# First-pass issue order of a fused four-layer graph kernel: the default scheduler in place of a manual PE and DVE schedule, and a later request for the layer-2 result tile

A Trainium2 kernel in Tile, reviewed for correctness before it was run.

## The reference

~~~python
import numpy as np
import jax
import jax.numpy as jnp
def _softmax(x, axis=-1):
    return jax.nn.softmax(x, axis=axis)
def _gelu(x):
    return jax.nn.gelu(x, approximate=True)
def _silu(x):
    return jax.nn.silu(x)
def _sigmoid(x):
    return jax.nn.sigmoid(x)
def _layernorm(x, axis=-1, eps=1e-5):
    m = jnp.mean(x, axis=axis, keepdims=True)
    v = jnp.var(x, axis=axis, keepdims=True)
    return (x - m) / jnp.sqrt(v + eps)
def _scatter_add(tgt, idx, src, axis=0):
    return tgt.at[idx].add(src)
def _segment_sum(src, seg, n):
    return jax.ops.segment_sum(src, seg, n)
kernel_name = 'mk_adj_preln_d4_adj_256_7b1ac9'
def setup_inputs(seed: int = 0):
    np.random.seed(seed)
    _w = jnp.asarray
    def _rec_inputs():
        import jax
        import jax.numpy as jnp
        _gk = jax.random.key(seed)
        x = -0.0001546 + 1 * jax.random.normal(jax.random.fold_in(_gk, 1), (128, 128, 256), jnp.float32)
        _a = jax.random.bernoulli(jax.random.fold_in(_gk, 2), 0.125, (128, 128))
        _a = jnp.logical_or(_a, jnp.swapaxes(_a, -1, -2))
        _a = jnp.logical_or(_a, jnp.eye(128, dtype=bool))
        _af = _a.astype(jnp.float32)
        _af = _af * jax.random.uniform(jax.random.fold_in(_gk, 3), (128, 128), jnp.float32, 0.05, 0.999927)
        adj = _af
        return x, adj
    x, adj = _rec_inputs()
    def _L0_gnn_setup():
        import jax, jax.numpy as jnp
        import numpy as np
        B, N, D = (4096, 128, 256)
        key = jax.random.key(seed)
        ks = jax.random.split(key, 6)
        return {'label': jax.random.normal(ks[0], (B, N, D), dtype=jnp.float32), 'adj_in': jax.random.uniform(ks[1], (N, N), dtype=jnp.float32), 'adj_out': jax.random.uniform(ks[2], (N, N), dtype=jnp.float32), 'edge_bias': jnp.zeros((N, D), dtype=jnp.float32), 'gate_weight': jax.random.normal(ks[3], (D, 1), dtype=jnp.float32) * (6.0 / (D + 1)) ** 0.5, 'bias_gate': jnp.zeros((N, 1), dtype=jnp.float32), 'out_edge_bias': jnp.zeros((N, D), dtype=jnp.float32), 'out_gate_weight': jax.random.normal(ks[4], (D, 1), dtype=jnp.float32) * (6.0 / (D + 1)) ** 0.5, 'out_bias_gate': jnp.zeros((N, 1), dtype=jnp.float32), 'loop_gate': jax.random.normal(ks[5], (D, 1), dtype=jnp.float32) * (6.0 / (D + 1)) ** 0.5}
    _L0_gnn_all = _L0_gnn_setup()
    _L0_gnn_in = {k: v for k, v in _L0_gnn_all.items() if k in ('edge_bias', 'gate_weight', 'bias_gate', 'out_edge_bias', 'out_gate_weight', 'out_bias_gate', 'loop_gate', )}
    del _L0_gnn_all
    def _L1_gnn_setup():
        import jax, jax.numpy as jnp
        import numpy as np
        NEG = -1e+30
        key = jax.random.key(seed)
        ks = jax.random.split(key, 4)
        B, T, C = (4, 4096, 256)
        x = jax.random.normal(ks[0], (B, T, C), dtype=jnp.float32)
        adj_mask = jax.random.normal(ks[1], (T, T), dtype=jnp.float32)
        Wqkv = jax.random.normal(ks[2], (C, 3 * C), dtype=jnp.float32) * (1.0 / np.sqrt(C))
        Wo = jax.random.normal(ks[3], (C, C), dtype=jnp.float32) * (1.0 / np.sqrt(C))
        return {'x': x, 'adj_mask': adj_mask, 'Wqkv': Wqkv, 'Wo': Wo}
    _L1_gnn_all = _L1_gnn_setup()
    _L1_gnn_in = {k: v for k, v in _L1_gnn_all.items() if k in ('Wqkv', 'Wo', )}
    del _L1_gnn_all
    def _L2_gnn_setup():
        import jax, jax.numpy as jnp
        import numpy as np
        N = 4096
        NFEAT, NHID, NCLASS = (256, 512, 256)
        B = 4
        def _slconv(x, adj, S, W):
            support = jnp.einsum('bnf,fh->bnh', x, W)
            weighting = adj * S
            return jnp.einsum('nm,bmh->bnh', weighting, support)
        key = jax.random.key(seed)
        ks = jax.random.split(key, 6)
        x = jax.random.normal(ks[0], (B, N, NFEAT), dtype=jnp.float32)
        adj = jax.random.uniform(ks[1], (N, N), dtype=jnp.float32)
        S = jnp.ones((N, N), dtype=jnp.float32)
        W1 = jax.random.normal(ks[2], (NFEAT, NHID), dtype=jnp.float32) / np.sqrt(NFEAT)
        W2 = jax.random.normal(ks[3], (NHID, 2 * NHID), dtype=jnp.float32) / np.sqrt(NHID)
        W3 = jax.random.normal(ks[4], (2 * NHID, NCLASS), dtype=jnp.float32) / np.sqrt(2 * NHID)
        return {'x': x, 'adj': adj, 'S': S, 'W1': W1, 'W2': W2, 'W3': W3}
    _L2_gnn_all = _L2_gnn_setup()
    _L2_gnn_in = {k: v for k, v in _L2_gnn_all.items() if k in ('W1', 'W2', 'W3', )}
    del _L2_gnn_all
    def _L3_gnn_setup():
        import jax, jax.numpy as jnp
        import numpy as np
        EPS = 1e-05
        def _batchnorm(x, gamma, beta):
            mu = jnp.mean(x, axis=0)
            var = jnp.var(x, axis=0)
            return (x - mu) * jax.lax.rsqrt(var + EPS) * gamma + beta
        key = jax.random.key(seed)
        ks = jax.random.split(key, 4)
        b, n, d, h, o = (32, 2048, 256, 512, 256)
        features = jax.random.normal(ks[0], (b, n, d), dtype=jnp.float32)
        A = jax.random.uniform(ks[1], (n, n), dtype=jnp.float32)
        lim1 = float(np.sqrt(6.0 / (d + h)))
        W1 = jax.random.uniform(ks[2], (h, d), minval=-lim1, maxval=lim1, dtype=jnp.float32)
        b1 = jnp.zeros((h,), jnp.float32)
        lim2 = float(np.sqrt(6.0 / (h + o)))
        W2 = jax.random.uniform(ks[3], (o, h), minval=-lim2, maxval=lim2, dtype=jnp.float32)
        b2 = jnp.zeros((o,), jnp.float32)
        g1 = jnp.ones((h,), jnp.float32)
        be1 = jnp.zeros((h,), jnp.float32)
        g2 = jnp.ones((o,), jnp.float32)
        be2 = jnp.zeros((o,), jnp.float32)
        return {'features': features, 'A': A, 'W1': W1, 'b1': b1, 'g1': g1, 'be1': be1, 'W2': W2, 'b2': b2, 'g2': g2, 'be2': be2}
    _L3_gnn_all = _L3_gnn_setup()
    _L3_gnn_in = {k: v for k, v in _L3_gnn_all.items() if k in ('W1', 'b1', 'g1', 'be1', 'W2', 'b2', 'g2', 'be2', )}
    del _L3_gnn_all
    return {
        "x": x,
        "adj": adj,
        "L0_gnn_edge_bias": _L0_gnn_in["edge_bias"],
        "L0_gnn_gate_weight": _L0_gnn_in["gate_weight"],
        "L0_gnn_bias_gate": _L0_gnn_in["bias_gate"],
        "L0_gnn_out_edge_bias": _L0_gnn_in["out_edge_bias"],
        "L0_gnn_out_gate_weight": _L0_gnn_in["out_gate_weight"],
        "L0_gnn_out_bias_gate": _L0_gnn_in["out_bias_gate"],
        "L0_gnn_loop_gate": _L0_gnn_in["loop_gate"],
        "L1_gnn_Wqkv": _L1_gnn_in["Wqkv"],
        "L1_gnn_Wo": _L1_gnn_in["Wo"],
        "L2_gnn_W1": _L2_gnn_in["W1"],
        "L2_gnn_W2": _L2_gnn_in["W2"],
        "L2_gnn_W3": _L2_gnn_in["W3"],
        "L3_gnn_W1": _L3_gnn_in["W1"],
        "L3_gnn_b1": _L3_gnn_in["b1"],
        "L3_gnn_g1": _L3_gnn_in["g1"],
        "L3_gnn_be1": _L3_gnn_in["be1"],
        "L3_gnn_W2": _L3_gnn_in["W2"],
        "L3_gnn_b2": _L3_gnn_in["b2"],
        "L3_gnn_g2": _L3_gnn_in["g2"],
        "L3_gnn_be2": _L3_gnn_in["be2"],
    }
def reference(x, adj, L0_gnn_edge_bias, L0_gnn_gate_weight, L0_gnn_bias_gate, L0_gnn_out_edge_bias, L0_gnn_out_gate_weight, L0_gnn_out_bias_gate, L0_gnn_loop_gate, L1_gnn_Wqkv, L1_gnn_Wo, L2_gnn_W1, L2_gnn_W2, L2_gnn_W3, L3_gnn_W1, L3_gnn_b1, L3_gnn_g1, L3_gnn_be1, L3_gnn_W2, L3_gnn_b2, L3_gnn_g2, L3_gnn_be2):
    import jax
    import jax.numpy as jnp
    def _L0_gnn_ref(label, adj_in, adj_out, edge_bias, gate_weight, bias_gate, out_edge_bias, out_gate_weight, out_bias_gate, loop_gate):
        import jax, jax.numpy as jnp
        import numpy as np
        B, N, D = (4096, 128, 256)
        h = label
        origin = jax.lax.stop_gradient(jnp.where(adj_in <= 0, adj_in, 1.0))
        h_in = jnp.einsum('mn,bnd->bmd', origin * adj_in, h)
        in_gate = jnp.einsum('bnd,do->bno', h, gate_weight) + bias_gate
        msg_in = (h_in + edge_bias) * jax.nn.sigmoid(in_gate)
        h_out = jnp.einsum('mn,bnd->bmd', origin.T * adj_out, h)
        out_gate = jnp.einsum('bnd,do->bno', h, out_gate_weight) + out_bias_gate
        msg_out = (h_out + out_edge_bias) * jax.nn.sigmoid(out_gate)
        lp_gate = jnp.einsum('bnd,do->bno', h, loop_gate)
        msg_loop = h * jax.nn.sigmoid(lp_gate)
        return jax.nn.relu(msg_in + msg_out + msg_loop)
    def _L1_gnn_ref(x, adj_mask, Wqkv, Wo):
        import jax, jax.numpy as jnp
        import numpy as np
        NEG = -1e+30
        B, T, C = x.shape
        qkv = x @ Wqkv
        q, k, v = jnp.split(qkv, 3, axis=-1)
        scale = 1.0 / jnp.sqrt(jnp.asarray(C, dtype=x.dtype))
        scores = jnp.einsum('btd,bsd->bts', q, k) * scale + adj_mask
        causal = jnp.tril(jnp.ones((T, T), dtype=bool))
        scores = jnp.where(causal, scores, NEG)
        attn = jax.nn.softmax(scores, axis=-1)
        y = jnp.einsum('bts,bsd->btd', attn, v)
        return y @ Wo
    def _L2_gnn_ref(x, adj, S, W1, W2, W3):
        import jax, jax.numpy as jnp
        import numpy as np
        N = 4096
        NFEAT, NHID, NCLASS = (256, 512, 256)
        B = 4
        def _slconv(x, adj, S, W):
            support = jnp.einsum('bnf,fh->bnh', x, W)
            weighting = adj * S
            return jnp.einsum('nm,bmh->bnh', weighting, support)
        h = jax.nn.relu(_slconv(x, adj, S, W1))
        h = jax.nn.relu(_slconv(h, adj, S, W2))
        return _slconv(h, adj, S, W3)
    def _L3_gnn_ref(features, A, W1, b1, g1, be1, W2, b2, g2, be2):
        import jax, jax.numpy as jnp
        import numpy as np
        EPS = 1e-05
        def _batchnorm(x, gamma, beta):
            mu = jnp.mean(x, axis=0)
            var = jnp.var(x, axis=0)
            return (x - mu) * jax.lax.rsqrt(var + EPS) * gamma + beta
        b, n, d = features.shape
        A_norm = A + jnp.eye(n, dtype=A.dtype)
        deg = jnp.sum(A_norm, axis=0) + jnp.sum(A_norm, axis=1) - jnp.diagonal(A_norm)
        dinv = jax.lax.rsqrt(deg)
        A_hat = A_norm * dinv[:, None] * dinv[None, :]
        agg = jnp.einsum('nm,bmd->bnd', A_hat, features)
        x = agg.reshape(-1, d)
        h = jax.nn.relu(_batchnorm(x @ W1.T + b1, g1, be1))
        out = h @ W2.T + b2
        out = _batchnorm(out, g2, be2)
        return out.reshape(b, n, -1)
    h = jnp.maximum(_layernorm(x, axis=-1), 0.0)
    x = x + _L0_gnn_ref(h, adj, adj, L0_gnn_edge_bias, L0_gnn_gate_weight, L0_gnn_bias_gate, L0_gnn_out_edge_bias, L0_gnn_out_gate_weight, L0_gnn_out_bias_gate, L0_gnn_loop_gate)
    h = jnp.maximum(_layernorm(x, axis=-1), 0.0)
    x = x + _L1_gnn_ref(h, adj, L1_gnn_Wqkv, L1_gnn_Wo)
    h = jnp.maximum(_layernorm(x, axis=-1), 0.0)
    x = x + _L2_gnn_ref(h, adj, adj, L2_gnn_W1, L2_gnn_W2, L2_gnn_W3)
    h = jnp.maximum(_layernorm(x, axis=-1), 0.0)
    x = x + _L3_gnn_ref(h, adj, L3_gnn_W1, L3_gnn_b1, L3_gnn_g1, L3_gnn_be1, L3_gnn_W2, L3_gnn_b2, L3_gnn_g2, L3_gnn_be2)
    return x
~~~

## The kernel before

This version deadlocked:

~~~text
DeadlockException: Deadlock detected!
Tile x_4_1201 (needed by I-1202, InstDMACopy from kernel.py::78) is waiting for a slot of tag 'x' of pool 'xin' (bufs=4); all of that tag's slots are held by x_0_79, x_1_123, x_2_127, x_3_713.
Tile u_0_563 (needed by I-572, InstTensorTensor from kernel.py::475) is waiting for a slot of tag 'um' of pool 'work' (bufs=1); all of that tag's slots are held by m_1_546.
If the tiles on a line above must be live at the same time, raise bufs= for their tag or give some of them another tag.
  line 733, in kernel: with _tile.TileContext(nc) as tc:
~~~

~~~python
from contextlib import ExitStack
import concourse.bass as bass
import concourse.tile as tile
from concourse import mybir
from concourse.masks import make_identity
from concourse._compat import with_exitstack
FP = mybir.dt.float32
AF = mybir.ActivationFunctionType
ALU = mybir.AluOpType
AX = mybir.AxisListType
PSUM = bass.MemoryType.PSUM
DRAM = bass.MemoryType.DRAM
P = 128
LN_EPS = 1e-5
BN_EPS = 1e-5
NEG = -1e30
@with_exitstack
def kernel_body(
    ctx: ExitStack,
    tc: tile.TileContext,
    x: bass.AP,
    adj: bass.AP,
    edge_bias: bass.AP,
    gate_weight: bass.AP,
    bias_gate: bass.AP,
    out_edge_bias: bass.AP,
    out_gate_weight: bass.AP,
    out_bias_gate: bass.AP,
    loop_gate: bass.AP,
    Wqkv: bass.AP,
    Wo: bass.AP,
    W1: bass.AP,
    W2: bass.AP,
    W3: bass.AP,
    bW1: bass.AP,
    b1: bass.AP,
    g1: bass.AP,
    be1: bass.AP,
    bW2: bass.AP,
    b2: bass.AP,
    g2: bass.AP,
    be2: bass.AP,
    out: bass.AP,
):
    nc = tc.nc
    B, N, D = x.shape
    G = 4
    NG = B // G
    T = G * N
    DC = D // P
    H1 = W1.shape[1]
    HC1 = H1 // P
    H2 = W2.shape[1]
    HC2 = H2 // P
    F1 = bW1.shape[0]
    FC = F1 // P
    assert N == P and T == 512 and D == 256 and H1 == 512 and B % G == 0
    const = ctx.enter_context(tc.tile_pool(name="const", bufs=1))
    scratch = ctx.enter_context(tc.tile_pool(name="scratch", bufs=1, space=DRAM))
    psum = ctx.enter_context(tc.tile_pool(name="psum", bufs=8, space=PSUM))
    def bank(shape, name):
        return psum.tile(shape, FP, tag="bank", name=name)
    def rows(w):
        return w.rearrange("(c p) f -> p c f", p=P)
    ident = const.tile([P, P], FP, name="ident")
    make_identity(nc, ident)
    adj_sb = const.tile([P, P], FP, name="adj_sb")
    nc.sync.dma_start(adj_sb, adj)
    zs = ExitStack()
    zp = zs.enter_context(tc.tile_pool(name="zp", bufs=2, side="right"))
    ZT = {}
    passA = ExitStack()
    weights = passA.enter_context(tc.tile_pool(name="weights", bufs=1))
    xin = passA.enter_context(tc.tile_pool(name="xin", bufs=4))
    X = {}
    def load_x(g):
        X[g] = xin.tile([P, G, D], FP, tag="x", name=f"x_{g}")
        nc.sync.dma_start(X[g], x[g * G : (g + 1) * G].rearrange("b n d -> n b d"))
    load_x(0)
    w1 = weights.tile([P, DC, H1], FP, name="w1")
    w2 = weights.tile([P, HC1, H2], FP, name="w2")
    w3 = weights.tile([P, HC2, D], FP, name="w3")
    eb = weights.tile([P, D], FP, name="eb")
    oeb = weights.tile([P, D], FP, name="oeb")
    gw = weights.tile([P, 3, D], FP, name="gw")
    gb = const.tile([P, 3], FP, name="gb")
    nhalf = const.tile([P, 8], FP, name="nhalf")
    adjT = const.tile([P, P], FP, name="adjT")
    ain = const.tile([P, P], FP, name="ain")
    aout = const.tile([P, P], FP, name="aout")
    maskb = const.tile([P, P], FP, name="maskb")
    a2T = const.tile([P, P], FP, name="a2T")
    ahT = const.tile([P, P], FP, name="ahT")
    m_qk = weights.tile([P, DC, D], FP, name="m_qk")
    w_vo = weights.tile([P, DC, D], FP, name="w_vo")
    bw1T = weights.tile([P, DC, F1], FP, name="bw1T")
    NV = 3 * FC + 3 * DC
    vecs = const.tile([P, NV], FP, name="vecs")
    stats1 = const.tile([P, FC, NG, 6], FP, name="stats1")
    stats2 = const.tile([P, DC, NG, 6], FP, name="stats2")
    nc.gpsimd.memset(nhalf, -0.5)
    nc.gpsimd.memset(gb, 0.0)
    for i, v in enumerate((gate_weight, out_gate_weight, loop_gate)):
        nc.scalar.dma_start(
            gw[:, i, :], bass.AP(tensor=v.tensor, offset=v.offset, ap=[[0, P], [1, D]])
        )
    nc.scalar.dma_start(gb[:, 0:1], bias_gate)
    nc.scalar.dma_start(gb[:, 1:2], out_bias_gate)
    w = passA.enter_context(tc.tile_pool(name="work", bufs=2))
    small = passA.enter_context(tc.tile_pool(name="small", bufs=4))
    wide1 = w.tile([P, HC2 * T], FP, tag="h2T", name="wide1", bufs=1)
    wide2 = w.tile([P, 3 * HC2 * T // 4], FP, tag="h2s", name="wide2", bufs=1)
    taken = {}
    def part_of(tile_, *shape):
        n = 1
        for k in shape:
            n *= k
        at = taken.get(id(tile_), 0)
        taken[id(tile_)] = at + n
        flat = tile_[:, at : at + n]
        return flat.rearrange("p (a b) -> p a b", a=shape[0]) if len(shape) == 2 else flat
    wqkv, wT = part_of(wide2, DC, 3 * D), part_of(wide2, 3 * DC, D)
    wo = part_of(wide1, DC, D)
    bw1, bw2, bw2t = part_of(wide1, FC, D), part_of(wide1, DC, F1), part_of(wide1, FC, D)
    an, anT, dscr, f = (part_of(wide1, P) for _ in range(4))
    pos = dscr
    vrow = small.tile([NV, P], FP, name="vrow", bufs=1)
    deg = small.tile([P, 4], FP, name="deg", bufs=1)
    dinv = small.tile([P, 1], FP, name="dinv", bufs=1)
    nc.sync.dma_start(wqkv, rows(Wqkv))
    nc.sync.dma_start(wo, rows(Wo))
    nc.sync.dma_start(eb, edge_bias)
    nc.sync.dma_start(oeb, out_edge_bias)
    load_x(1)
    nc.sync.dma_start(w1, rows(W1))
    nc.sync.dma_start(w2, rows(W2))
    load_x(2)
    nc.sync.dma_start(w3, rows(W3))
    nc.sync.dma_start(bw1, rows(bW1))
    nc.sync.dma_start(bw2, rows(bW2))
    at = 0
    for v in (b1, g1, be1, b2, g2, be2):
        k = v.shape[0] // P
        nc.sync.dma_start(vrow[at : at + k, :], v.rearrange("(c p) -> c p", p=P))
        at += k
    def inv_sqrt(dst, src, eps):
        if eps:
            nc.vector.tensor_scalar(dst, src, eps, None, ALU.add)
            src = dst
        nc.gpsimd.tensor_tensor(dst, src, nhalf[:, : dst.shape[1]], ALU.pow)
    def quarters(a):
        k, t = a.shape[1] // 2, a.shape[2] // 2
        return a[:, :k, :t], a[:, k:, :t], a[:, :k, t:], a[:, k:, t:]
    def set_of(b, extra):
        b11, b21, b12, b22 = quarters(b)
        return b11, b21, b22, extra[:, 2], extra[:, 0], extra[:, 1], b12
    def seven_of(b, name, extra=None):
        b11, b21, b12, b22 = quarters(b)
        if extra is None:
            extra = weights.tile([P, 3, b.shape[1] // 2, b.shape[2] // 2], FP, name=f"{name}_s")
        operands = set_of(b, extra)
        t4n, t1, t2 = operands[3:6]
        nc.gpsimd.tensor_tensor(t1, b12, b11, ALU.subtract)
        nc.gpsimd.tensor_tensor(t2, b22, t1, ALU.subtract)
        nc.gpsimd.tensor_tensor(t4n, b21, t2, ALU.subtract)
        nc.gpsimd.tensor_tensor(b12, b22, b12, ALU.subtract)
        return operands
    BW2T = scratch.tile([P, FC, D], FP, name="BW2T")
    BW2S = scratch.tile([P, 3, FC // 2, D // 2], FP, name="BW2S")
    bw2s = bw1[:, :3, :].rearrange("p a (b c) -> p a b c", b=FC // 2)
    def turned(dst, src, nr, name):
        ncol = src.shape[-1] // P
        for c in range(ncol):
            pt = bank([P, nr, P], f"{name}_{c}")
            for r in range(nr):
                nc.tensor.transpose(pt[:, r, :], src[:, r, c * P : (c + 1) * P], ident)
            nc.scalar.copy(dst[:, c, :].rearrange("p (r q) -> p r q", r=nr), pt)
    pa = bank([P, P], "pa")
    nc.tensor.transpose(pa, adj_sb, ident)
    nc.vector.tensor_copy(adjT, pa)
    for dst, src in ((ain, adj_sb), (aout, adjT)):
        nc.vector.tensor_scalar(pos, src, 0.0, None, ALU.is_gt)
        nc.vector.scalar_tensor_tensor(f, src, 0.0, pos, ALU.min, ALU.add)
        nc.vector.tensor_tensor(dst, f, adj_sb, ALU.mult)
    SETS = {}
    def prepare():
        turned(wT, wqkv, DC, "wqkvT")
        for dst, l0, right, name in (
            (m_qk, 0, wT[:, DC : 2 * DC, :], "pqk"),
            (w_vo, 2 * DC, wo, "pvo"),
        ):
            for i in range(DC):
                pw = bank([P, D], f"{name}_{i}")
                for j in range(DC):
                    nc.tensor.matmul(
                        pw, wT[:, l0 + j, i * P : (i + 1) * P], right[:, j, :],
                        start=(j == 0), stop=(j == DC - 1),
                    )
                nc.scalar.copy(dst[:, i, :], pw)
        yield
        nc.gpsimd.affine_select(
            out=maskb, in_=adj_sb, compare_op=ALU.is_ge, fill=NEG, base=0,
            pattern=[[-1, P]], channel_multiplier=1,
        )
        SETS["q"], SETS["v"] = seven_of(m_qk, "m_qk"), seven_of(w_vo, "w_vo")
        yield
        nc.vector.tensor_tensor(a2T, adjT, adjT, ALU.mult)
        SETS["1"] = seven_of(w1, "w1")
        yield
        SETS["2"] = seven_of(w2, "w2")
        SETS["3"] = seven_of(w3, "w3")
        yield
        turned(bw1T, bw1, FC, "bw1T")
        turned(bw2t, bw2, DC, "bw2T")
        seven_of(bw2t, "bw2t", bw2s)
        nc.sync.dma_start(BW2S, bw2s)
        nc.sync.dma_start(BW2T, bw2t)
        yield
        nc.vector.tensor_tensor(an, adj_sb, ident, ALU.add)
        nc.vector.tensor_tensor(anT, adjT, ident, ALU.add)
        nc.vector.tensor_reduce(deg[:, 0:1], anT, AX.X, ALU.add)
        nc.vector.tensor_reduce(deg[:, 1:2], an, AX.X, ALU.add)
        nc.vector.scalar_tensor_tensor(
            dscr, an, 1.0, ident, ALU.mult, ALU.mult, accum_out=deg[:, 2:3]
        )
        nc.vector.tensor_tensor(deg[:, 3:4], deg[:, 0:1], deg[:, 1:2], ALU.add)
        nc.vector.tensor_tensor(deg[:, 3:4], deg[:, 3:4], deg[:, 2:3], ALU.subtract)
        inv_sqrt(dinv, deg[:, 3:4], 0.0)
        nc.vector.tensor_scalar(an, an, dinv, None, ALU.mult)
        ph = bank([P, P], "ph")
        nc.tensor.transpose(ph, an, ident)
        nc.vector.tensor_scalar(ahT, ph, dinv, None, ALU.mult)
        pv = bank([P, NV], "pv")
        nc.tensor.transpose(pv, vrow, ident[:NV, :NV])
        nc.vector.tensor_copy(vecs, pv)
        yield
        SETS["b"] = seven_of(bw1T, "bw1T")
    o1 = 3 * FC
    b1_c, g1_c, be1_c = (vecs[:, i * FC : (i + 1) * FC] for i in range(3))
    b2_c, g2_c, be2_c = (vecs[:, o1 + i * DC : o1 + (i + 1) * DC] for i in range(3))
    LAST = NG - 1
    Z = [scratch.tile([P, FC, T], FP, name=f"z_{g}") for g in range(NG)]
    X3 = [scratch.tile([P, G, D], FP, name=f"x3_{g}") for g in range(NG)]
    def norm(g, layer):
        xt = X[g]
        st = small.tile([P, G, 6], FP, tag="st", name=f"st{layer}_{g}")
        mv = small.tile([P, G, 2], FP, tag="mv", name=f"mv{layer}_{g}")
        for b in range(G):
            nc.vector.bn_stats(st[:, b, :], xt[:, b, :])
        for b in range(G):
            nc.vector.bn_aggr(mv[:, b, :], st[:, b, :])
        rs = small.tile([P, G], FP, tag="rs", name=f"rs{layer}_{g}")
        nc.gpsimd.tensor_scalar(rs, mv[:, :, 1], LN_EPS, None, ALU.add)
        nc.gpsimd.tensor_tensor(rs, rs, nhalf[:, :G], ALU.pow)
        sh = small.tile([P, G], FP, tag="sh", name=f"sh{layer}_{g}")
        nc.gpsimd.tensor_scalar(sh, mv[:, :, 0], -1.0, None, ALU.mult)
        nc.gpsimd.tensor_tensor(sh, sh, rs, ALU.mult)
        h = w.tile([P, G, D], FP, tag="h", name=f"h{layer}_{g}", bufs=3)
        for b in range(G):
            nc.scalar.activation(
                h[:, b, :], xt[:, b, :], AF.Relu, bias=sh[:, b : b + 1], scale=rs[:, b : b + 1]
            )
        return h
    def mixed(dst, src, aT, name, evict):
        for c in range(src.shape[-1] // P):
            pm = bank([P, G, P], f"{name}_{c}")
            for b in range(G):
                nc.tensor.matmul(
                    pm[:, b, :], src[:, b, c * P : (c + 1) * P], aT, start=True, stop=True
                )
            evict(dst[:, c, :], pm.rearrange("p b n -> p (b n)"))
    def sums(engine, a, extra, s3=None):
        a11, a12, a21, a22 = a
        s3 = a21 if s3 is None else s3
        s1, s2, s4 = (extra[:, i] for i in range(3))
        engine.tensor_tensor(s1, a21, a22, ALU.add)
        engine.tensor_tensor(s2, s1, a11, ALU.subtract)
        engine.tensor_tensor(s4, a12, s2, ALU.subtract)
        engine.tensor_tensor(s3, a11, a21, ALU.subtract)
        return a11, a12, s4, a22, s1, s2, s3
    def quarters_t(aT):
        return quarters(aT)
    def rows_by_half(a_r, b_r, wide):
        def product(r, pb, first):
            nk = a_r[r].shape[1]
            for rr in range(2):
                for c in range(nk):
                    nc.tensor.matmul(
                        pb[:, rr, :], a_r[r][:, c, rr * P : (rr + 1) * P], b_r[r][:, c, :wide],
                        start=(first and rr == 0 and c == 0), stop=(c == nk - 1),
                        skip_group_check=True,
                    )
        return product
    def columns_by_half(a_r, b_r, j0):
        def product(r, pb, first):
            nk = a_r[r].shape[1]
            for jj in range(2):
                at = (j0 + jj) * P
                for c in range(nk):
                    nc.tensor.matmul(
                        pb[:, jj, :], b_r[r][:, c, at : at + P], a_r[r][:, c, :],
                        start=(first and jj == 0 and c == 0), stop=(c == nk - 1),
                        skip_group_check=True,
                    )
        return product
    def seven(product, put, shape, name, pool=None):
        def kept(pb, i):
            t = (pool or w).tile(shape, FP, tag="kept", name=f"{name}_t{i}", bufs=6)
            nc.scalar.copy(t, pb)
            return t
        px = bank(shape, f"{name}_x")
        product(0, px, True)
        t1 = kept(px, 1)
        yield
        py = bank(shape, f"{name}_y")
        product(1, py, True)
        put((0, 0), py, t1)
        yield
        pz = bank(shape, f"{name}_z")
        product(4, pz, True)
        t5 = kept(pz, 5)
        yield
        product(5, px, False)
        t2 = kept(px, 2)
        yield
        product(2, pz, False)
        put((0, 1), pz, t2)
        yield
        product(6, px, False)
        put((1, 1), px, t5)
        yield
        product(3, px, False)
        put((1, 0), px, None)
        yield
    def layer0(g):
        xt = X[g]
        h = norm(g, 0)
        yield
        gl = small.tile([P, G, 3], FP, tag="gl", name=f"gl_{g}")
        gs = w.tile([P, D], FP, tag="gs", name=f"gs_{g}", bufs=1)
        for b in range(G):
            for i in range(3):
                nc.vector.scalar_tensor_tensor(
                    gs, h[:, b, :], 1.0, gw[:, i, :], ALU.mult, ALU.mult,
                    accum_out=gl[:, b, i : i + 1],
                )
            if b == 1:
                yield
        nc.vector.tensor_tensor(gl, gl, gb[:, None, :].to_broadcast([P, G, 3]), ALU.add)
        gt = small.tile([P, G, 3], FP, tag="gt", name=f"gt_{g}")
        nc.scalar.activation(gt, gl, AF.Sigmoid)
        yield
        um = w.tile([P, 2, G, D], FP, tag="um", name=f"m_{g}", bufs=1)
        bias = um[:, 0]
        cmb, cmbT = (
            um[:, 1, 2 * k : 2 * k + 2, :].rearrange("p a (b n) -> p (a b) n", n=P) for k in range(2)
        )
        for b in range(G):
            nc.scalar.activation(bias[:, b, :], eb, AF.Copy, scale=gt[:, b, 0:1])
            nc.scalar.activation(cmb[:, b, :], ain, AF.Copy, scale=gt[:, b, 0:1])
            nc.vector.scalar_tensor_tensor(
                cmb[:, b, :], aout, gt[:, b, 1:2], cmb[:, b, :], ALU.mult, ALU.add
            )
            nc.vector.scalar_tensor_tensor(
                cmb[:, b, :], ident, gt[:, b, 2:3], cmb[:, b, :], ALU.mult, ALU.add
            )
        yield
        for b in range(G):
            nc.vector.scalar_tensor_tensor(
                bias[:, b, :], oeb, gt[:, b, 1:2], bias[:, b, :], ALU.mult, ALU.add
            )
        pc = bank([P, G, P], f"pc_{g}")
        for b in range(G):
            nc.tensor.transpose(pc[:, b, :], cmb[:, b, :], ident)
        nc.vector.tensor_copy(cmbT, pc)
        yield
        for q in range(G // 2):
            pm = bank([P, 2, D], f"pm_{g}_{q}")
            for r in range(2):
                b = 2 * q + r
                nc.tensor.matmul(pm[:, r, :], cmbT[:, b, :], h[:, b, :], start=True, stop=True)
            half = slice(2 * q, 2 * q + 2)
            nc.vector.tensor_tensor(bias[:, half, :], pm, bias[:, half, :], ALU.add)
        yield
        nc.vector.scalar_tensor_tensor(xt, bias, 0.0, xt, ALU.max, ALU.add)
        yield
    def layer1(g):
        xt = X[g]
        h = norm(g, 1)
        yield
        hT = w.tile([P, DC, T], FP, tag="dT", name=f"hT_{g}", bufs=2)
        for c in range(DC):
            pt = bank([P, G, P], f"pt_{g}_{c}")
            for b in range(G):
                nc.tensor.transpose(pt[:, b, :], h[:, b, c * P : (c + 1) * P], ident)
            evict = nc.vector.tensor_copy if c else nc.scalar.copy
            evict(hT[:, c, :], pt.rearrange("p b n -> p (b n)"))
        ex = w.tile([P, 4, 1, T // 2], FP, tag="ex", name=f"hs_{g}", bufs=2)
        hs = sums(nc.vector, quarters_t(hT), ex, ex[:, 3])
        yield
        qv = w.tile([P, 2, DC, 2, D], FP, tag="qv", name=f"qv_{g}", bufs=1)
        def product(r, pb, first):
            nc.tensor.matmul(
                pb[:, 0, :], SETS["q"][r][:, 0, :], hs[r][:, 0, :],
                start=first, stop=True, skip_group_check=True,
            )
            for rr in range(2):
                nc.tensor.matmul(
                    pb[:, 1, rr * P : (rr + 1) * P], hs[r][:, 0, rr * P : (rr + 1) * P],
                    SETS["v"][r][:, 0, :], start=False, stop=True, skip_group_check=True,
                )
        def put(ij, pb, other):
            dst = qv[:, ij[0], ij[1]]
            if other is None:
                nc.scalar.copy(dst, pb)
            else:
                nc.vector.tensor_tensor(dst, pb, other, ALU.add)
        yield from seven(product, put, [P, 2, D], f"pqv_{g}")
        def v_of(b):
            return qv[:, b // 2, :, 1, (b % 2) * P : (b % 2 + 1) * P]
        ps = bank([P, G, P], f"ps_{g}")
        for b in range(G):
            for c in range(DC):
                nc.tensor.matmul(
                    ps[:, b, :], qv[:, b // 2, c, 0, (b % 2) * P : (b % 2 + 1) * P],
                    hT[:, c, b * P : (b + 1) * P],
                    start=(c == 0), stop=(c == DC - 1),
                )
        p = w.tile([P, G, P], FP, tag="p", name=f"p_{g}", bufs=1)
        nc.vector.scalar_tensor_tensor(
            p, ps, 1.0 / D**0.5, maskb[:, None, :].to_broadcast([P, G, P]), ALU.mult, ALU.add
        )
        nmax = small.tile([P, G], FP, tag="nmax", name=f"nmax_{g}")
        nc.vector.tensor_reduce(nmax, p, AX.X, ALU.max, negate=True)
        psumr = small.tile([P, G], FP, tag="psumr", name=f"psumr_{g}")
        for b in range(G):
            nc.scalar.activation(
                p[:, b, :], p[:, b, :], AF.Exp, bias=nmax[:, b : b + 1],
                accum_out=psumr[:, b : b + 1],
            )
        rsum = small.tile([P, G], FP, tag="rsum", name=f"rsum_{g}")
        nc.vector.reciprocal(rsum, psumr)
        yield
        pp = bank([P, G, P], f"pp_{g}")
        for b in range(G):
            nc.tensor.transpose(pp[:, b, :], p[:, b, :], ident)
        pT = w.tile([P, G, P], FP, tag="pT", name=f"pT_{g}", bufs=1)
        nc.vector.tensor_copy(pT, pp)
        yield
        for q in range(G // 2):
            py = bank([P, 2, D], f"py_{g}_{q}")
            for r in range(2):
                b = 2 * q + r
                nc.tensor.matmul(py[:, r, :], pT[:, b, :], v_of(b), start=True, stop=True)
            for r in range(2):
                b = 2 * q + r
                nc.vector.scalar_tensor_tensor(
                    xt[:, b, :], py[:, r, :], rsum[:, b : b + 1], xt[:, b, :], ALU.mult, ALU.add
                )
        yield
        h = norm(g, 2)
        yield
        mT = w.tile([P, DC, T], FP, tag="dT", name=f"mT_{g}", bufs=2)
        mixed(mT, h, a2T, f"pm2_{g}", nc.scalar.copy)
        ex = w.tile([P, 3, 1, T // 2], FP, tag="ex", name=f"ms_{g}", bufs=2)
        ms = sums(nc.vector, quarters_t(mT), ex)
        yield
        u = w.tile([P, G, H1], FP, tag="um", name=f"u_{g}", bufs=1)
        def put(ij, pb, other):
            i, j = ij
            dst = u[:, 2 * i : 2 * i + 2, j * H1 // 2 : (j + 1) * H1 // 2]
            if other is None:
                nc.scalar.activation(dst, pb, AF.Relu)
            else:
                nc.vector.tensor_tensor(dst, pb, other, ALU.add)
                nc.scalar.activation(dst, dst, AF.Relu)
        yield from seven(
            rows_by_half(ms, SETS["1"], H1 // 2), put, [P, 2, H1 // 2], f"pu_{g}"
        )
        uT = w.tile([P, HC1, T], FP, tag="uT", name=f"uT_{g}", bufs=1)
        mixed(uT, u, a2T, f"pmu_{g}", nc.vector.tensor_copy)
        ex = w.tile([P, 3, HC1 // 2, T // 2], FP, tag="us", name=f"us_{g}", bufs=1)
        US[g] = sums(nc.vector, quarters_t(uT), ex)
        yield
    def layer2(g):
        xt, us = X[g], US[g]
        h2T = w.tile([P, HC2, T], FP, tag="h2T", name=f"h2T_{g}", bufs=1)
        a11, a12, a21, a22 = quarters_t(h2T)
        ex = w.tile([P, 3, HC2 // 2, T // 2], FP, tag="h2s", name=f"h2s_{g}", bufs=1)
        h2s = (a11, a12, ex[:, 2], a22, ex[:, 0], ex[:, 1], a21)
        def wide(q):
            def put(ij, pb, other):
                i, j = ij
                j = j * HC2 // 2 + 2 * q
                dst = h2T[:, j : j + 2, i * T // 2 : (i + 1) * T // 2]
                if other is None:
                    nc.scalar.activation(dst, pb, AF.Relu)
                    mine = slice(2 * q, 2 * q + 2)
                    sums(
                        nc.vector,
                        [a[:, mine] for a in (a11, a12, a21, a22)], ex[:, :, mine],
                    )
                else:
                    nc.vector.tensor_tensor(dst, pb, other, ALU.add)
                    nc.scalar.activation(dst, dst, AF.Relu)
            return seven(
                columns_by_half(us, SETS["2"], 2 * q), put, [P, 2, T // 2], f"p2_{g}_{q}"
            )
        s = w.tile([P, G, D], FP, tag="qv", name=f"s_{g}", bufs=1)
        def put_s(ij, pb, other):
            i, j = ij
            dst = s[:, 2 * i : 2 * i + 2, j * P : (j + 1) * P]
            if other is None:
                nc.scalar.copy(dst, pb)
            else:
                nc.vector.tensor_tensor(dst, pb, other, ALU.add)
        yield from wide(0)
        late = wide(1)
        for _ in range(6):
            yield next(late)
        third = seven(rows_by_half(h2s, SETS["3"], P), put_s, [P, 2, P], f"p3_{g}")
        yield next(third)
        yield from late
        yield from third
        for q in range(G // 2):
            pr = bank([P, 2, D], f"pr_{g}_{q}")
            nc.tensor.matmul(pr, a2T, s[:, 2 * q : 2 * q + 2, :], start=True, stop=True)
            nc.vector.tensor_tensor(
                xt[:, 2 * q : 2 * q + 2, :], pr, xt[:, 2 * q : 2 * q + 2, :], ALU.add
            )
        nc.gpsimd.dma_start(X3[g], xt)
        yield
    def layer3(g):
        h = norm(g, 3)
        yield
        gT = w.tile([P, DC, T], FP, tag="dT", name=f"gT_{g}", bufs=2)
        mixed(gT, h, ahT, f"pg_{g}", nc.vector.tensor_copy)
        ex = w.tile([P, 3, 1, T // 2], FP, tag="ex", name=f"gs_{g}", bufs=2)
        gs = sums(nc.vector, quarters_t(gT), ex)
        yield
        z = ZT[g] = [zp.tile([P, 2, T], FP, tag="z", name=f"zo_{g}_{j}") for j in range(2)]
        done = []
        def put(ij, pb, other):
            i, j = ij
            dst = z[j][:, :, i * T // 2 : (i + 1) * T // 2]
            if other is None:
                nc.scalar.copy(dst, pb)
            else:
                nc.vector.tensor_tensor(dst, pb, other, ALU.add)
            done.append(j)
            if done.count(j) == 2:
                for jj in range(2):
                    nc.vector.bn_stats(stats1[:, 2 * j + jj, g, :], z[j][:, jj, :])
                if g != LAST:
                    nc.sync.dma_start(Z[g][:, 2 * j : 2 * j + 2, :], z[j])
        yield from seven(columns_by_half(gs, SETS["b"], 0), put, [P, 2, T // 2], f"pz_{g}")
    TURN = "CCBCABBCDABCBBCABDDCBADCDDBDCDCBACBBCACACCCbBCBBCBCBBCBCBCBd"
    US = {}
    AHEAD = 3
    def part(f, g):
        return f(g) if 0 <= g < NG else iter(())
    with tc.manual_schedule(engines={mybir.EngineType.PE, mybir.EngineType.DVE}):
        FILL = "apaapaaaaBBABBBBBBBpBABBBApBABBpABBpABBABB"
        stream = {"a": layer0(0), "p": prepare(), "B": layer1(0), "A": part(layer0, 1)}
        for k in FILL:
            next(stream[k])
        assert all(next(stream[k], k) == k for k in "aAB")
        bs, ds = part(layer1, 1), stream["p"]
        next(bs)
        for g in range(NG):
            if g + AHEAD < NG:
                load_x(g + AHEAD)
            stream = {
                "A": part(layer0, g + 2), "B": bs, "C": layer2(g), "D": ds,
                "b": part(layer1, g + 2), "d": layer3(g),
            }
            for k in TURN:
                next(stream[k], None)
            assert all(next(stream[k], k) == k for k in "ABCD")
            bs, ds = stream["b"], stream["d"]
        for _ in ds:
            pass
    passA.close()
    def bn_affine(stats, nch, gam, bet, name, bias=None):
        mv = const.tile([P, nch, 2], FP, name=f"mv_{name}")
        for j in range(nch):
            nc.vector.bn_aggr(mv[:, j, :], stats[:, j].rearrange("p g s -> p (g s)"))
        mean = mv[:, :, 0]
        if bias is not None:
            mean = const.tile([P, nch], FP, name=f"mean_{name}")
            nc.vector.tensor_tensor(mean, mv[:, :, 0], bias, ALU.add)
        sc = const.tile([P, nch], FP, name=f"sc_{name}")
        inv_sqrt(sc, mv[:, :, 1], BN_EPS)
        nc.vector.tensor_tensor(sc, sc, gam, ALU.mult)
        sh = const.tile([P, nch], FP, name=f"sh_{name}")
        nc.vector.tensor_tensor(sh, mean, sc, ALU.mult)
        nc.vector.tensor_tensor(sh, bet, sh, ALU.subtract)
        if bias is not None:
            part = const.tile([P, nch], FP, name=f"part_{name}")
            nc.vector.tensor_tensor(part, bias, sc, ALU.mult)
            nc.vector.tensor_tensor(sh, sh, part, ALU.add)
        return sc, sh
    keep = ctx.enter_context(tc.tile_pool(name="keep", bufs=1, reuse_waits="tile"))
    O = [keep.tile([P, DC, T], FP, name=f"o_{g}") for g in range(NG)]
    EARLY, LATE = 4, 11
    x3p = ctx.enter_context(tc.tile_pool(name="x3p", bufs=EARLY, reuse_waits="tile"))
    zin = zs.enter_context(
        tc.tile_pool(name="zin", bufs=3, side="right", reuse_waits="tile")
    )
    zw = zs.enter_context(tc.tile_pool(name="zw", bufs=2, side="right", reuse_waits="tile"))
    bw2T = keep.tile([P, FC, D], FP, name="bw2T")
    nc.scalar.dma_start(bw2T, BW2T)
    bw2s = keep.tile([P, 3, FC // 2, D // 2], FP, name="bw2s_late")
    nc.scalar.dma_start(bw2s, BW2S)
    BW2R = set_of(bw2T, bw2s)
    ORDER = [LAST, *range(LAST)]
    AT_ONCE = 3
    R = {}
    def load_z(n):
        z = zin.tile([P, FC, T], FP, tag="zi", name=f"zi_{ORDER[n]}")
        nc.sync.dma_start(z, Z[ORDER[n]])
        ZT[ORDER[n]] = [z[:, :FC // 2, :], z[:, FC // 2 :, :]]
    def load_x3(g, pool, tag):
        R[g] = pool.tile([P, G, D], FP, tag=tag, name=f"x3i_{g}")
        nc.gpsimd.dma_start(R[g], X3[g])
    def second(g):
        zl, zr = ZT[g]
        ex = zw.tile([P, 2, FC // 2, T // 2], FP, tag="zs", name=f"zs_{g}")
        a11, a21, a12, a22 = (z[:, :, i * T // 2 : (i + 1) * T // 2] for z in (zl, zr) for i in range(2))
        s1, s2 = ex[:, 0], ex[:, 1]
        a_r = a11, a12, a12, a22, s1, s2, a21
        for j in range(FC):
            z = ZT[g][j // 2][:, j % 2, :]
            nc.scalar.activation(
                z, z, AF.Relu, bias=sh1[:, j : j + 1], scale=sc1[:, j : j + 1],
            )
            yield
        nc.vector.tensor_tensor(s1, a21, a22, ALU.add)
        nc.vector.tensor_tensor(a21, a11, a21, ALU.subtract)
        nc.vector.tensor_tensor(s2, s1, a11, ALU.subtract)
        yield
        def product(r, pb, first):
            for c in range(FC // 2):
                nc.tensor.matmul(
                    pb, BW2R[r][:, c, :], a_r[r][:, c, :],
                    start=(first and c == 0), stop=(c == FC // 2 - 1), skip_group_check=True,
                )
            if r == 1:
                nc.vector.tensor_tensor(a12, a12, s2, ALU.subtract)
        done = []
        def put(ij, pb, other):
            i, j = ij
            dst = O[g][:, j, i * T // 2 : (i + 1) * T // 2]
            if other is None:
                nc.scalar.copy(dst, pb)
            else:
                nc.vector.tensor_tensor(dst, pb, other, ALU.add)
            done.append(j)
            if done.count(j) == 2:
                nc.vector.bn_stats(stats2[:, j, g, :], O[g][:, j, :])
        yield from seven(product, put, [P, T // 2], f"po_{g}", zw)
    for n in range(1, 1 + AT_ONCE):
        load_z(n)
    sc1, sh1 = bn_affine(stats1, FC, g1_c, be1_c, "bn1", b1_c)
    PREPARE = FC + 1
    now = second(LAST)
    for _ in range(PREPARE + 1):
        next(now)
    for n, g in enumerate(ORDER):
        then = second(ORDER[n + 1]) if n + 1 < NG else iter(())
        for _ in range(PREPARE):
            next(now)
            next(then, None)
        next(then, None)
        for _ in now:
            pass
        now = then
        if n + 1 + AT_ONCE < NG:
            load_z(n + 1 + AT_ONCE)
        if n % 4 == 3 and n // 4 < EARLY:
            load_x3(n // 4, x3p, "x3")
    zs.close()
    late = ctx.enter_context(tc.tile_pool(name="late", bufs=LATE, reuse_waits="tile"))
    def load_later(g):
        load_x3(g, *((x3p, "x3") if g % (EARLY + LATE) < EARLY else (late, "x3l")))
    for g in range(EARLY, EARLY + LATE):
        load_later(g)
    sc2, sh2 = bn_affine(stats2, DC, g2_c, be2_c, "bn2", b2_c)
    for g in range(NG):
        x3 = R[g]
        for i in range(DC):
            nc.scalar.activation(
                O[g][:, i, :], O[g][:, i, :], AF.Identity,
                bias=sh2[:, i : i + 1], scale=sc2[:, i : i + 1],
            )
        for q in range(G // 2):
            pt = bank([P, 2, D], f"pto_{g}_{q}")
            for r in range(2):
                b = 2 * q + r
                for i in range(DC):
                    nc.tensor.transpose(
                        pt[:, r, i * P : (i + 1) * P], O[g][:, i, b * P : (b + 1) * P], ident
                    )
            half = slice(2 * q, 2 * q + 2)
            nc.vector.tensor_tensor(x3[:, half, :], pt, x3[:, half, :], ALU.add)
            at = g * G + 2 * q
            nc.sync.dma_start(out[at : at + 2].rearrange("b n d -> n b d"), x3[:, half, :])
        if g + EARLY + LATE < NG:
            load_later(g + EARLY + LATE)
_INS = [
    "x", "adj", "L0_gnn_edge_bias", "L0_gnn_gate_weight", "L0_gnn_bias_gate",
    "L0_gnn_out_edge_bias", "L0_gnn_out_gate_weight", "L0_gnn_out_bias_gate",
    "L0_gnn_loop_gate", "L1_gnn_Wqkv", "L1_gnn_Wo", "L2_gnn_W1", "L2_gnn_W2",
    "L2_gnn_W3", "L3_gnn_W1", "L3_gnn_b1", "L3_gnn_g1", "L3_gnn_be1", "L3_gnn_W2",
    "L3_gnn_b2", "L3_gnn_g2", "L3_gnn_be2",
]
_OUTS = [((128, 128, 256), "float32")]
def kernel(**inputs):
    import numpy as _np
    import concourse.bacc as _bacc
    import concourse.tile as _tile
    from concourse import mybir as _mybir
    from concourse.bass_utils import run_bass_kernel_spmd as _run
    nc = _bacc.Bacc("TRN2", target_bir_lowering=False, num_devices=1)
    arrays, args = {}, []
    for name in _INS:
        a = _np.ascontiguousarray(inputs[name])
        arrays[f"in_{name}_dram"] = a
        args.append(nc.dram_tensor(f"in_{name}_dram", a.shape, _mybir.dt.from_np(a.dtype), kind="ExternalInput").ap())
    for i, (shape, dtype) in enumerate(_OUTS):
        dt = _mybir.dt.from_np(_np.dtype(dtype))
        args.append(nc.dram_tensor(f"out_{i}_dram", shape, dt, kind="ExternalOutput").ap())
    with _tile.TileContext(nc) as tc:
        kernel_body(tc, *args)
    r = _run(nc, [arrays], core_ids=[0])
    got = tuple(r.results[0][f"out_{i}_dram"] for i in range(len(_OUTS)))
    return got[0]
~~~

## The change

The kernel fuses four pre-norm graph layers over 32 groups of four batches. Generators for the layers are interleaved by the strings `FILL` and `TURN`, so that matmuls of one group cover vector work of another. This version drops the fixed issue order on PE and DVE and lets the scheduler move ready work past instructions that wait for a slot. It also requests the layer-2 result tile only when `put_s` first writes it, so that it shares the `qv` slot after the attention operands are finished.

~~~diff
--- before.py
+++ after.py
@@ -505,12 +505,14 @@
                     nc.scalar.activation(dst, dst, AF.Relu)
             return seven(
                 columns_by_half(us, SETS["2"], 2 * q), put, [P, 2, T // 2], f"p2_{g}_{q}"
             )
-        s = w.tile([P, G, D], FP, tag="qv", name=f"s_{g}", bufs=1)
+        S = []
         def put_s(ij, pb, other):
             i, j = ij
-            dst = s[:, 2 * i : 2 * i + 2, j * P : (j + 1) * P]
+            if not S:
+                S.append(w.tile([P, G, D], FP, tag="qv", name=f"s_{g}", bufs=1))
+            dst = S[0][:, 2 * i : 2 * i + 2, j * P : (j + 1) * P]
             if other is None:
                 nc.scalar.copy(dst, pb)
             else:
                 nc.vector.tensor_tensor(dst, pb, other, ALU.add)
@@ -523,9 +525,9 @@
         yield from late
         yield from third
         for q in range(G // 2):
             pr = bank([P, 2, D], f"pr_{g}_{q}")
-            nc.tensor.matmul(pr, a2T, s[:, 2 * q : 2 * q + 2, :], start=True, stop=True)
+            nc.tensor.matmul(pr, a2T, S[0][:, 2 * q : 2 * q + 2, :], start=True, stop=True)
             nc.vector.tensor_tensor(
                 xt[:, 2 * q : 2 * q + 2, :], pr, xt[:, 2 * q : 2 * q + 2, :], ALU.add
             )
         nc.gpsimd.dma_start(X3[g], xt)
@@ -558,29 +560,28 @@
     US = {}
     AHEAD = 3
     def part(f, g):
         return f(g) if 0 <= g < NG else iter(())
-    with tc.manual_schedule(engines={mybir.EngineType.PE, mybir.EngineType.DVE}):
-        FILL = "apaapaaaaBBABBBBBBBpBABBBApBABBpABBpABBABB"
-        stream = {"a": layer0(0), "p": prepare(), "B": layer1(0), "A": part(layer0, 1)}
-        for k in FILL:
-            next(stream[k])
-        assert all(next(stream[k], k) == k for k in "aAB")
-        bs, ds = part(layer1, 1), stream["p"]
-        next(bs)
-        for g in range(NG):
-            if g + AHEAD < NG:
-                load_x(g + AHEAD)
-            stream = {
-                "A": part(layer0, g + 2), "B": bs, "C": layer2(g), "D": ds,
-                "b": part(layer1, g + 2), "d": layer3(g),
-            }
-            for k in TURN:
-                next(stream[k], None)
-            assert all(next(stream[k], k) == k for k in "ABCD")
-            bs, ds = stream["b"], stream["d"]
-        for _ in ds:
-            pass
+    FILL = "apaapaaaaBBABBBBBBBpBABBBApBABBpABBpABBABB"
+    stream = {"a": layer0(0), "p": prepare(), "B": layer1(0), "A": part(layer0, 1)}
+    for k in FILL:
+        next(stream[k])
+    assert all(next(stream[k], k) == k for k in "aAB")
+    bs, ds = part(layer1, 1), stream["p"]
+    next(bs)
+    for g in range(NG):
+        if g + AHEAD < NG:
+            load_x(g + AHEAD)
+        stream = {
+            "A": part(layer0, g + 2), "B": bs, "C": layer2(g), "D": ds,
+            "b": part(layer1, g + 2), "d": layer3(g),
+        }
+        for k in TURN:
+            next(stream[k], None)
+        assert all(next(stream[k], k) == k for k in "ABCD")
+        bs, ds = stream["b"], stream["d"]
+    for _ in ds:
+        pass
     passA.close()
     def bn_affine(stats, nch, gam, bet, name, bias=None):
         mv = const.tile([P, nch, 2], FP, name=f"mv_{name}")
         for j in range(nch):
~~~

## The check

The check is the build for the chip, then a run in the instruction-level simulator with its race detector on. The run must end, and the outputs must be finite and agree with the reference within bounds. The ways it can end:

A. it passes
B. a data race: two accesses to the same memory (SBUF, PSUM or DRAM) that nothing orders, a PSUM bank conflict among them
C. a semaphore race: a wait that different increments can meet, or an increment or clear that is not ordered with a wait and can change what the wait sees
D. deadlock or hang: instructions wait on each other for ever, whether the build finds the cycle, the simulator stops, or the run times out
E. NaN or inf turns up in an output or on the way
F. wrong values: finite, but they differ from the reference by more than the check allows
G. a read of memory that was never written or still holds another tile's data, or an access out of bounds
H. the build refuses the kernel: no space, an operand or instruction that the hardware rules do not allow, or a check of the builder such as low-precision accumulation
I. the chip stops the program with an error

## The review, before the run

**Slots, the largest risk.** The earlier failure was over `um` (`bufs=1`), shared by `m_g` and `u_g`. In `FILL` the order is A4, B15, B16, p5, A5, B17, B18, p6, A6, B19, B20, A7. Tile `m_1` is first written in A4 and last read in A7. Tile `u_0` is first written in B16 by `put((0, 0), py, t1)`. With PE and DVE fixed in code order, B16 blocked A5 to A7.

With that order gone, A5 to A7 must be able to run before B16.
- They need `gt_1`, `h0_1`, `oeb`, `ident` and the banks `pc_1`, `pm_1_0`, `pm_1_1`.
- Banks first written from B15 on are `pu_0_x`, `pu_0_y`, six from `turned` in p5, `pc_1`, `pu_0_z`, `ph`, `pv` and the two `pm_1`.
- Only `pu_0_x`, `pu_0_y` and `pu_0_z` stay held for `u_0`. The p5 and p6 banks drain through ACT or DVE without `u`.
- That is three of eight slots held, so the chain finishes, `m_1` is released and `u_0` proceeds. A strictly rotating bank slot would break this, but the deadlock message lists slots as a pool.

**Steady trips.** `TURN` holds 22 C, 21 B, 7 A, 8 D, one `b` and one `d`, matching the yields. By position in the string:
- `um`: `m_{g+2}` 22–40, `u_{g+1}` 48–59. Safe.
- `qv`: `qv_{g+1}` 7–35, `s_g` 43–58. `S` is filled by the first `put_s`, before `S[0]` feeds `pr`. Safe.
- `dT` (2): `hT` 3–27, `gT` 9–30, `mT` 45–57. Safe. `ex` has shorter lives in the same order.
- `h` (3): at most two live. `uT`/`us`: written at 59, read up to 42 of the next trip.
- `h2T`/`h2s`: `wide1` and `wide2` are finished within `FILL`; afterwards each has one owner per trip.
- `kept` (6): at most two per active product, three streams. Banks: at most seven of eight.
- `x` (4): `load_x(g + AHEAD)` joins `x_g`, `x_{g+1}`, `x_{g+2}`; `x_{g-1}` ends with `norm(g - 1, 3)` at the `d` of the trip before.

Since code order is valid for every tag outside that `FILL` stretch, the earliest unscheduled instruction can always get its slot.

**Second pass.** `load_z(n + 1 + AT_ONCE)` asks for a fourth `zi` while three are live. It waits for `second(ORDER[n + 1])`, which needs nothing from that load. `zs` (2), `kept` (6), `x3p` and `late` follow code order.

**PSUM bits, the place deserving the least trust.** Bank order on PE was fixed before and now rests on dependencies. In `ps`, batch 1 with c=0 is ready after `put((0,0))`, while batch 0 with c=1 waits for `put((0,1))`. As the Trainium skill's "PSUM — Partial Sum Buffer" says, a starting matmul clears the bits of the whole bank, so swapping those two would lose batch 0's partial sum. Dependencies within a PSUM tile are kept per bank, so the order holds. The same rule protects `start=(first and rr == 0 and c == 0)` and the later accumulations into `px`.

**Data movement.** `BW2T`, `BW2S`, `Z` and `X3` are pool tiles, so DMA writes and reads are ordered. In-place updates such as `s3 = a21` follow the reads in `sums`. Layer 1 keeps `hT` intact for `ps` by using `ex[:, 3]`.

**Space.** The first pass needs about 9.2+8.2+69.6+16.4+105.5+2.2 = 211.1 kB per partition; the second about 210.9 kB; the tail about 208.9 kB. The Trainium skill's "SBUF — State Buffer" gives about 208 KiB, or 213.0 kB. Tight, but it fits. `wide1` is used to exactly 4096 elements and `wide2` to 3072.

**Numerics.** The seven-product algebra checks: `px` collects products 0, 5, 6, 3; `t4n = b21 - t2` has the sign needed for block (1,0). All arithmetic is fp32. The batch-norm bias cancels correctly. The mask uses a finite -1e30 and every softmax row keeps its diagonal. `deg` is positive.

Chances: A 0.74, B 0.03, C 0.01, D 0.11, E 0.01, F 0.05, G 0.01, H 0.03, I 0.01.
Forecast: A

## The result

The version passed the check.

## Why

**The slot cycle in `FILL`.** The earlier run decides this place. Tag `um` has one slot (`bufs=1`), shared by `m_g` of `layer0` and `u_g` of `layer1`. Counting segments, that stretch of `FILL` runs A4, B15, B16, p5, A5, B17, B18, p6, A6, B19, B20, A7.

`m_1` comes first in code: it is first written in A4 and last read in A7 by `nc.vector.scalar_tensor_tensor(xt, bias, 0.0, xt, ALU.max, ALU.add)`. `u_0` comes second: it is first written in B16 by the `tensor_tensor` in `put`. The holder's remaining DVE work, A5 to A7, stands after the waiter's first write.

With DVE held to code order, B16 waited for A7, and A7 stood behind B16. This is the message's line "waiting for a slot of tag 'um'" with `m_1_546` as holder. The line about `x_4` follows from it. `load_x(g + AHEAD)` asks for `x_4` at `g = 1`, and `x_0` is last read by `norm(0, 3)`, at the `d` that ends trip 0. That work lies behind the blocked stretch.

The new version drops `tc.manual_schedule`. A5 to A7 need `gt_1`, the layer-0 `h`, constants and PSUM banks, and nothing from `u_0`. They may therefore run before B16, after which `m_1` frees the slot.

**PSUM banks on that escape path.** Banks share one tag and are first written in code order, so `pc_1` and `pm_1` come after `pu_0_x`, `pu_0_y` and the six banks of `turned` in p5. Of the banks first written from B15 to A6, only `pu_0_x`, `pu_0_y` and `pu_0_z` can be held up by `u_0`, which is three of eight. The p5 and p6 banks drain without it. Had eight of the banks ahead of `pm_1` depended on `u_0`, the cycle would have closed again through tag `bank` (not run).

**Steady trips.** By position in `TURN`, `m_{g+2}` lives from 22 to 40 and `u_{g+1}` from 48 to 59. `qv_{g+1}` lives from 7 to 35 and `s_g` from 43 to 58. These lives do not overlap, so the conflict over `um` lay in the prologue.

**The later request for `s`.** The first `put_s` is the second segment of `third`, at position 43. The read `S[0][:, 2 * q : 2 * q + 2, :]` is at 58. The four puts cover both halves of both axes, so no byte of the tile is read unwritten. A missing quadrant would have been a read of bytes that still belong to an earlier tile of tag `qv`, which the simulator refuses.

**PSUM written bits.** With PE order no longer fixed, `ps` relies on the ordering kept between accesses to one bank of one tile. `start=(c == 0)` for batch 1 clears the bits of the whole bank. If it ran before batch 0's `c = 1`, that matmul would overwrite the first partial sum. The simulator follows those bits, and the values agreed.

**What stays open.** Two edits went in together. A tile gets its slot at its first write, and that write did not move, so the `s` edit probably changes nothing here. Neither edit alone was run. Nor was a reordered `FILL` under the manual schedule, for example with A5 to A7 before B16. The order the scheduler actually chose is not shown.

## On a chip

The pass says nothing of speed, and the fixed PE and DVE order that was dropped may have been there for it; no timing is shown. The Trainium skill's "ScalarE: Activation LUTs" describes `Exp` and `Sigmoid` as table fits generated to error budgets of 400 and 40 ULP, so the margin against the reference on a chip remains to be measured.

## The review in hindsight

The forecast was right. The step that decided it was placing A4, B16 and A5 to A7 in code order, seeing that A5 to A7 need nothing from `u_0`, and then checking the second resource: "That is three of eight slots held, so the chain finishes". Without that bank count, the removal of the manual schedule would only have looked sufficient.

Two gaps are real but small. The review never mentions tag `z` of pool `zp` (`bufs=2`), whose two tiles per group are refilled each trip after the store to `Z[g]`. The code closes this: `zo_g` is written at positions 19 to 30 of one trip and the next pair a full trip later, with the store ordered between them. The review also did not say that the edit to `s` leaves the first write where it was, so it did not separate the edit that answers the deadlock message from the one that does not touch `um`.

## What to carry to other kernels

When two tiles share a single slot, list the first write and last read of each in issue order, in the prologue as well as in the steady loop. Under a fixed engine order, a first write that stands before the holder's last read on the same engine is a deadlock. When the fixed order is dropped, show that the holder's remaining work needs nothing from the waiter, and count the other shared slots, such as PSUM banks, that the blocked side can hold meanwhile. Then recheck every PSUM accumulation whose correctness had leaned on the fixed matmul order.
